# A change to a kernel

A Trainium2 kernel in raw Bass. Each change is traced through the code before it is run; then its result is given, and at the end why.

## The inputs

From the reference program:

~~~python
kernel_name = 'mk_perceiver_d1_seqx_r4_3c84a5'
~~~

The reference program's inputs, by name, type and shape:

~~~text
x: float32 [1, 128, 256]
ctx_1024: float32 [1, 12544, 256]
L0_xattn_Wq: float32 [256, 256]
L0_xattn_bq: float32 [256]
L0_xattn_Wk: float32 [256, 256]
L0_xattn_bk: float32 [256]
L0_xattn_Wv: float32 [256, 256]
L0_xattn_bv: float32 [256]
L0_xattn_Wo: float32 [256, 256]
L0_xattn_bo: float32 [256]
L0_attn_wg_w: float32 [256, 256]
L0_attn_wg_b: float32 [256]
L0_attn_wq_w: float32 [256, 256]
L0_attn_wq_b: float32 [256]
L0_attn_wk_w: float32 [256, 256]
L0_attn_wk_b: float32 [256]
L0_attn_wv_w: float32 [256, 256]
L0_attn_wv_b: float32 [256]
L0_attn_out_w: float32 [256, 256]
L0_attn_out_b: float32 [256]
L0_ffn_attn_norm_w: float32 [256]
L0_ffn_ffn_norm_w: float32 [256]
L0_ffn_wq: float32 [256, 256]
L0_ffn_wk: float32 [256, 256]
L0_ffn_wv: float32 [256, 256]
L0_ffn_wo: float32 [256, 256]
L0_ffn_router_w: float32 [256, 8]
L0_ffn_w1: float32 [8, 256, 512]
L0_ffn_w3: float32 [8, 256, 512]
L0_ffn_w2: float32 [8, 512, 256]
L0_ffn_freqs_cis: float32 [512, 16]
~~~

## The kernel

This version passes the check below. Parts that the changes do not touch are left out, as marked.

~~~python
from contextlib import ExitStack
import concourse.bass as bass
from concourse import mybir
F32 = mybir.dt.float32
F32R = mybir.dt.float32r
I32 = mybir.dt.int32
ALU = mybir.AluOpType
ACT = mybir.ActivationFunctionType
AX_X = mybir.AxisListType.X
P = 128
D = 256
DC = D // P
H = 16
HD = D // H
VW = HD + 1
PAIRS = H // 2
KEYS = 12544
BLOCKS = 7
CHUNKS = KEYS // P // BLOCKS
STEPS = CHUNKS // 2
HALF = CHUNKS // 2
GROUPS = 4
GH = H // GROUPS
EXPERTS = 8
INNER = 512
IC = INNER // P
SCALE = 0.25
MASKED = -4.0e9
EPS_LN, EPS_RMS, EPS_Z = 1e-5, 1e-6, 1e-6
WEIGHTS = ["xq", "xk", "xv", "xo", "aq", "ak", "av", "ag", "ao", "fq", "fk", "fv", "fo"]
BIASES = ["bxq", "bxk", "bxv", "bxo", "baq", "bak", "bav", "bag", "bao", "anw", "fnw"]
C_ID, C_BM, C_CA, C_HM, C_MM, C_LT = 0, 128, 256, 384, 392, 408
C_N = C_LT + EXPERTS * EXPERTS
COUNTING = [
    "ch_ready",
    "cl_ready",
    "kv_done",
    "kvf_ready",
    "kh_ready",
    "kl_ready",
    "val_ready",
    "kt_done",
    "kt_ready",
    "mx_done",
    "mx_read",
    "curmax_ready",
    "mparts_ready",
    "mt_done",
    "qmat_ready",
    "qmat1_ready",
    "bmax_ready",
    "sc_done",
    "exp_ready",
    "pv_done",
    "part_ready",
]
ONCE = [
    "pool_setup", "dve_ident", "dve_pvzero", "act_wkvh", "dve_wkvl",
    "dve_xn", "pe_xnT", "dve_xnT", "pe_q", "dve_qparts", "pe_qT", "dve_qmat", "act_qmat",
    "dve_dmax", "act_bw", "pe_partT", "dve_partT_read",
    "dve_att", "pe_attT", "dve_attT", "pe_xo",
    "dve_a_xn", "pe_a_xnT", "dve_a_xnT", "pe_a_proj", "dve_a_neg", "dve_a_vg", "act_a_exp", "dve_a_qkv",
    "pe_a_qT", "pe_a_kv", "dve_a_kvr", "pe_a_num", "dve_a_out", "pe_a_outT", "dve_a_outT", "pe_a_o",
    "dve_c_xn", "pe_c_xnT", "dve_c_xnT", "pe_c_proj", "dve_c_qk", "pe_c_qkT", "dve_c_kbd",
    "pe_c_scores", "dve_c_sub", "act_c_exp", "pe_c_pT", "dve_c_pT", "act_c_pT", "pe_c_pv",
    "dve_c_oT", "pe_c_o", "dve_c_att", "pe_c_attT", "dve_c_attT", "pe_c_proj_o",
    "dve_m_t", "pe_m_tT", "dve_m_tT", "pe_m_logits", "dve_m_sub", "act_m_exp", "dve_m_w",
    "pe_m_h1", "pe_m_h3", "act_m_sig", "dve_m_g", "pe_m_gT", "act_m_gT", "pe_m_down", "pe_m_all",
    "dve_fin",
]
LOADS = ["ld_x", "ld_const", "ld_q", "ld_kv", "ld_ctx0", "ld_ctx1", "ld_small", "ld_experts0",
         "ld_experts1", "ld_experts2", "ld_experts3", "experts_loaded", "stored"]
def perceiver_layer(nc, dr, out):
    ctx = ExitStack()
    with ctx:
        def sb(name, shape, dt=F32):
            return ctx.enter_context(nc.sbuf_tensor(name, shape, dt))
        S = {n: ctx.enter_context(nc.semaphore(n)) for n in COUNTING + ONCE + LOADS + ["dve_chain"]}
        x = sb("x_in", [P, D])
        w = {n: sb("w_" + n, [P, DC, D]) for n in WEIGHTS}
        router = sb("router", [P, DC, EXPERTS])
        bias = sb("bias", [P, len(BIASES), D])
        const = sb("const", [P, C_N])
        freqs = sb("freqs", [P, HD])
        ident_r = sb("ident_r", [P, P], F32R)
        ones = sb("ones", [P, 1])
        parts = sb("parts", [P, BLOCKS + 1, GROUPS * P])
        bmax = sb("bmax", [P, BLOCKS, H])
        small = sb("small", [P, 512])
        xn = sb("xn", [P, D])
        xnT = sb("xnT", [P, DC, P])
        ARENA = 142 * 1024
        at = [(nc.sbuf_base + 31) // 32 * 32]
        arena_end = at[0] + ARENA
        sb("arena", [P, ARENA // 4])
        arena_start = at[0]
        def place(name, shape, dt=F32):
            size = 4
            for n in shape[1:]:
                size *= n
            h = nc.alloc_sbuf_tensor_at(name, shape, dt, offset=at[0])
            at[0] += (size + 31) // 32 * 32
            assert at[0] <= arena_end, (name, at[0] - arena_end)
            return h
        kT = place("kT", [P, STEPS, PAIRS, 2 * P], F32R)
        ctxT = place("ctxT", [P, CHUNKS, DC, P])
        kparts = [place(f"kparts{i}", [P, PAIRS, P], F32R) for i in range(2)]
        val = place("val", [P, CHUNKS, H, VW])
        cparts = [place(f"cparts{i}", [P, 2, DC, P], F32R) for i in range(2)]
        wkv = place("wkv", [P, 2, DC, 2 * D], F32R)
        kvf = [place(f"kvf{i}", [P, 2, D]) for i in range(2)]
        kbias = place("kbias", [P, 2, D])
        probs = [place(f"probs{i}", [P, GH, P]) for i in range(GROUPS)]
        qmat = place("qmat", [P, H, P], F32R)
        qparts = place("qparts", [P, H, 96], F32R)
        stepmax = place("stepmax", [P, STEPS, H])
        curmax = place("curmax", [P, H])
        maxparts = place("maxparts", [P, P], F32R)
        at[0] = arena_start
        w3 = place("w3", [P, EXPERTS, DC, INNER])
        w1 = place("w1", [P, EXPERTS, DC, INNER])
        w2 = place("w2", [P, EXPERTS, IC, D])
        ta = place("ta", [P, 2 * D])
        tb = place("tb", [P, 2 * D])
        tc = place("tc", [P, 2 * D])
        sm = place("sm", [P, H, P])
        pT = place("pT", [P, H, P])
        kbd = place("kbd", [P, DC, H // DC, P])
        oT = place("oT", [P, GROUPS, P])
        vaug = place("vaug", [P, H, VW])
        kvr = place("kvr", [P, DC, P + H // DC])
        x1, x2, xl, hres = (place(n, [P, D]) for n in ("x1", "x2", "xl", "hres"))
        fin = place("fin", [P, D])
        share = place("share", [P, EXPERTS, 1])
        B = [ctx.enter_context(nc.psum_tensor(f"bank{i}", [P, 512], F32)) for i in range(8)]
        kv_bank, kt_bank, mx_bank, sc_bank, pv_bank = B[0], B[1], B[2:4], B[4:7], B[7]
        ident = const[:, C_ID:C_ID + P]
        def kv_of(b, j):
            odd = j % 2 == 1 if isinstance(b, int) and b == 0 else j % CHUNKS == 1
            return sc_bank[2] if odd else kv_bank
        def bv(first, n=1):
            i = BIASES.index(first)
            return bias[:, i:i + n, :]
        def per_head(v, n):
            return v.unsqueeze(2).broadcast_to([v.shape[0], v.shape[1], n])
        def over_heads(v, n):
            return v.unsqueeze(1).broadcast_to([v.shape[0], n, v.shape[1]])
        block = ctx.enter_context(nc.Block())
        @block.sync
        def _(sp):
            def ctx_load(b, half):
                if not isinstance(b, int) or b > 0:
                    sp.wait_ge(S["cl_ready"], b * CHUNKS - CHUNKS + HALF * (half + 1))
                sp.dma_start(ctxT[:, HALF * half:HALF * (half + 1), :, :],
                             dr["ctxT"][b, half]).then_inc(S[f"ld_ctx{half}"], 16)
            def weight(name):
                return w[name][:, :, :], dr["w_" + name].rearrange("(c p) n -> p c n", p=P)
            sp.dma_start(x[:, :], dr["x"]).then_inc(S["ld_x"], 16)
            sp.dma_start(*weight("xk")).then_inc(S["ld_kv"], 16)
            sp.dma_start(*weight("xv")).then_inc(S["ld_kv"], 16)
            sp.dma_start(const[:, :], dr["const"]).then_inc(S["ld_const"], 16)
            sp.dma_start(*weight("xq")).then_inc(S["ld_q"], 16)
            sp.dma_start(bias[:, :, :].rearrange("p n d -> p (n d)"), dr["biases"].partition_broadcast(P)
# ... lines 164 to 169 left out
            sp.dma_start(freqs[:, :], dr["freqs"][0:P, :]).then_inc(S["ld_small"], 16)
            with sp.Fori(1, BLOCKS, 1) as b:
                ctx_load(b, 0)
                ctx_load(b, 1)
            sp.wait_ge(S["pv_done"], BLOCKS * CHUNKS * GROUPS)
            sp.wait_ge(S["part_ready"], BLOCKS + 1)
            for e in range(0, EXPERTS, 2):
                for big, name in ((w1, "w1"), (w3, "w3")):
# ... lines 178 to 191 left out
        def _(pool):
# ... lines 193 to 200 left out
            def context_low(b, j):
                n = b * CHUNKS + j
                pool.wait_ge(S["ch_ready"], n + 1)
                pool.tensor_tensor(cparts[j % 2][:, 1, :, :], ctxT[:, j % CHUNKS, :, :],
                                   cparts[j % 2][:, 0, :, :].bitcast(F32), ALU.subtract
                                   ).then_inc(S["cl_ready"], 1)
            def low_parts(n, i):
                pool.wait_ge(S["kh_ready"], n + 1)
                pool.tensor_tensor(
                    kparts[i][:, :, 32:64],
                    kvf[i][:, 0, :].rearrange("p (a c) -> p a c", c=32),
                    kparts[i][:, :, 0:32].bitcast(F32), ALU.subtract).then_inc(S["kl_ready"], 1)
            def values(b, j):
                if not isinstance(b, int) or b > 0:
                    pool.wait_ge(S["pv_done"], b * (CHUNKS * GROUPS) - (CHUNKS - j - 1) * GROUPS)
                pool.tensor_tensor(
                    val[:, j, :, 0:HD],
                    kvf[j % 2][:, 1, :].rearrange("p (h d) -> p h d", d=HD),
                    bv("bxv")[:, 0, :].rearrange("p (h d) -> p h d", d=HD), ALU.add).then_inc(S["val_ready"], 1)
            def first_steps():
                for s in range(STEPS):
                    low_parts(2 * s + 1, 1)
                    values(0, 2 * s)
                    values(0, 2 * s + 1)
                    context_low(0, 2 * s + 4)
                    low_parts(2 * s + 2, 0)
                    if s < STEPS - 1:
                        context_low(0, 2 * s + 5)
            def steps(b, last):
                for s in range(STEPS):
                    if s > 0:
                        values(b, 2 * s - 1)
                    low_parts(b * CHUNKS + 2 * s + 1, 1)
                    if not (last and s == STEPS - 1):
                        context_low(b, 2 * s + 3)
                    values(b, 2 * s)
                    if not (last and s == STEPS - 1):
                        low_parts(b * CHUNKS + 2 * s + 2, 0)
                    if not (last and s >= STEPS - 2):
                        context_low(b, 2 * s + 4)
                values(b, CHUNKS - 1)
# ... lines 242 to 244 left out
            context_low(0, 2)
            context_low(0, 3)
            first_steps()
            with pool.Fori(1, BLOCKS - 1, 1) as b:
                steps(b, False)
            steps(BLOCKS - 1, True)
        @block.scalar
        def _(act):
            def context_high(b, j):
                n = b * CHUNKS + j
                act.wait_ge(S[f"ld_ctx{j % CHUNKS // HALF}"], (b + j // CHUNKS) * 16 + 16)
                if not isinstance(b, int) or n >= 2:
                    act.wait_ge(S["kv_done"], n - 1)
                act.activation(cparts[j % 2][:, 0, :, :], ctxT[:, j % CHUNKS, :, :], ACT.Copy
                               ).then_inc(S["ch_ready"], 1)
            act.wait_ge(S["ld_kv"], 32)
            for i, name in enumerate(("xk", "xv")):
                last = act.activation(wkv[:, 0, :, i * D:(i + 1) * D], w[name][:, :, :], ACT.Copy)
            last.then_inc(S["act_wkvh"], 1)
            context_high(0, 0)
            context_high(0, 1)
            act.wait_ge(S["pe_qT"], GROUPS)
            for g in (1, 3):
                act.activation(qmat[0:96, GH * g:GH * (g + 1), :],
                               B[2 + g][0:96, :].rearrange("p (h q) -> p h q", q=P), ACT.Copy
                               ).then_inc(S["act_qmat"], 1)
            def high_parts(n, i):
                act.wait_ge(S["kvf_ready"], n + 1)
                if not isinstance(n, int) or n >= 2:
                    act.wait_ge(S["kt_done"], 2 * n - 2)
                for seg in (0, 2):
                    last = act.activation(kparts[i][:, :, 32 * seg:32 * seg + 32],
                                          kvf[i][:, 0, :].rearrange("p (a c) -> p a c", c=32), ACT.Copy)
                last.then_inc(S["kh_ready"], 1)
            def keys_out(j, u):
                act.wait_ge(S["kt_done"], 2 * j + u + 1)
                act.activation(kT[:, j // 2, 4 * u:4 * u + 4, (j % 2) * P:(j % 2 + 1) * P],
                               kt_bank[:, :].rearrange("p (a k) -> p a k", k=P), ACT.Copy).then_inc(S["kt_ready"], 1)
            def max_rows(b):
                for h in range(GH, 2 * GH):
                    if h == GH:
                        act.wait_ge(S["mt_done"], b * 2 + 2)
                    last = act.activation(qmat[96:P, h, :], mx_bank[1][96:P, 0:P], ACT.Copy,
                                          scale=const[96:P, C_MM + h:C_MM + h + 1])
                last.then_inc(S["qmat1_ready"], 1)
            def part_out(c):
                act.activation(parts[:, c, :], pv_bank[:, :], ACT.Copy).then_inc(S["part_ready"], 1)
            def exponential(c, k):
                n = c * (CHUNKS * GROUPS) + k
                act.wait_ge(S["sc_done"], n + 1)
                if k >= GROUPS:
                    act.wait_ge(S["pv_done"], n - (GROUPS - 1))
                act.activation(probs[k % GROUPS][:, :, :],
                               sc_bank[k % 3][:, :].rearrange("p (h q) -> p h q", q=P), ACT.Exp
                               ).then_inc(S["exp_ready"], 1)
            def first_steps():
                for s in range(STEPS):
                    high_parts(2 * s + 1, 1)
                    context_high(0, 2 * s + 4)
                    keys_out(2 * s, 0)
                    keys_out(2 * s, 1)
                    high_parts(2 * s + 2, 0)
                    keys_out(2 * s + 1, 0)
                    if s < STEPS - 1:
                        context_high(0, 2 * s + 5)
                    keys_out(2 * s + 1, 1)
                max_rows(0)
            def steps(b, last):
                for s in range(STEPS):
                    k = 8 * s
                    exponential(b - 1, k)
                    if s == 0:
                        part_out(b - 1)
                    exponential(b - 1, k + 1)
                    if s > 0:
                        exponential(b - 1, k + 2)
                    high_parts(b * CHUNKS + 2 * s + 1, 1)
                    if s == 0:
                        exponential(b - 1, k + 2)
                    exponential(b - 1, k + 3)
                    if not (last and s == STEPS - 1):
                        context_high(b, 2 * s + 3)
                    for i in range(4, 7):
                        exponential(b - 1, k + i)
                    if not (last and s == STEPS - 1):
                        high_parts(b * CHUNKS + 2 * s + 2, 0)
                    exponential(b - 1, k + 7)
                    if not (last and s >= STEPS - 2):
                        context_high(b, 2 * s + 4)
                max_rows(b)
            act.wait_ge(S["pool_setup"], 1)
            high_parts(0, 0)
            context_high(0, 2)
            context_high(0, 3)
            first_steps()
            with act.Fori(1, BLOCKS - 1, 1) as b:
                steps(b, False)
            steps(BLOCKS - 1, True)
            for k in range(CHUNKS * GROUPS):
                exponential(BLOCKS - 1, k)
                if k == 0:
                    part_out(BLOCKS - 1)
                if k == 1:
                    act.wait_ge(S["dve_dmax"], 1)
                    act.activation(bmax[:, :, :], bmax[:, :, :], ACT.Exp).then_inc(S["act_bw"], 1)
            act.wait_ge(S["pv_done"], BLOCKS * CHUNKS * GROUPS)
            part_out(BLOCKS)
            act.wait_ge(S["dve_a_neg"], 1)
            act.activation(tc[:, :], tc[:, :], ACT.Exp).then_inc(S["act_a_exp"], 1)
            act.wait_ge(S["dve_a_vg"], 1)
            act.activation(tb[:, D:2 * D], tb[:, D:2 * D], ACT.Exp, scale=-1.0).then_inc(S["act_a_exp"], 1)
            for g in range(GROUPS):
                act.wait_ge(S["dve_c_sub"], g + 1)
                for h in range(GH * g, GH * (g + 1)):
                    last = act.activation(sm[:, h, :], sm[:, h, :], ACT.Exp, scale=SCALE,
                                          bias=small[:, 48 + h:49 + h])
                last.then_inc(S["act_c_exp"], 1)
            for g in (1, 3):
                act.wait_ge(S["pe_c_pT"], g + 1)
                act.activation(pT[:, GH * g:GH * (g + 1), :],
                               B[g][:, :].rearrange("p (h q) -> p h q", q=P), ACT.Copy).then_inc(S["act_c_pT"], 1)
            act.wait_ge(S["dve_m_sub"], 1)
            act.activation(small[:, 8:16], small[:, 8:16], ACT.Exp).then_inc(S["act_m_exp"], 1)
            def sigmoid(e, i):
                act.wait_ge(S["pe_m_h1"], e + 1)
                if not isinstance(e, int) or e >= 2:
                    act.wait_ge(S["dve_m_g"], e - 1)
                act.activation(sig[i], B[i][:, :], ACT.Sigmoid).then_inc(S["act_m_sig"], 1)
            def gated_out(e, i):
                act.wait_ge(S["pe_m_gT"], e + 1)
                if not isinstance(e, int) or e >= 2:
                    act.wait_ge(S["pe_m_down"], e - 1)
                act.activation(gT[i], B[4 + i][:, :], ACT.Copy).then_inc(S["act_m_gT"], 1)
            sig = [sm[:, 4 * i:4 * i + 4, :].rearrange("p a b -> p (a b)") for i in range(2)]
            gT = [pT[:, 4 * i:4 * i + 4, :].rearrange("p a b -> p (a b)") for i in range(2)]
            sigmoid(0, 0)
            sigmoid(1, 1)
            gated_out(0, 0)
            with act.Fori(1, EXPERTS // 2, 1) as m:
                for i in range(2):
                    sigmoid(m * 2 + i, i)
                    gated_out(m * 2 + (i - 1), 1 - i)
            gated_out(EXPERTS - 1, 1)
        @block.tensor
        def _(pe):
            def transpose_d(src, bank, done):
                for c in range(DC):
                    last = pe.transpose(bank[:, c * P:(c + 1) * P], src[:, c * P:(c + 1) * P], ident)
                last.then_inc(S[done], 1)
            def project(srcT, names, bank):
                for i, name in enumerate(names):
                    for c in range(DC):
                        last = pe.matmul(bank[:, i * D:(i + 1) * D], srcT[:, c, :], w[name][:, c, :],
                                         start=(c == 0), stop=(c == DC - 1))
                return last
            def keys_values(b, j, some=None):
                n = b * CHUNKS + j
                products = [(a, v, c) for a, v in ((0, 0), (1, 0), (0, 1)) for c in range(DC)]
                if some != 1:
                    pe.wait_ge(S["cl_ready"], n + 1)
                    if isinstance(b, int) and b == 0:
                        if j >= 2:
                            pe.wait_ge(S["kvf_ready"], n - 1)
                    elif j % CHUNKS == 2:
                        pe.wait_ge(S["kvf_ready"], n - 1)
                    elif j != 1 and j != CHUNKS + 1 and j > 0:
                        pe.wait_ge(S["kvf_ready"], n)
                bank = kv_of(b, j)
                for i, (a, v, c) in enumerate(products):
                    if some is None or i // (len(products) // 2) == some:
                        last = pe.matmul(bank[:, :], cparts[j % 2][:, a, c, :], wkv[:, v, c, :],
                                         start=(i == 0), stop=(i == len(products) - 1))
                if some != 0:
                    last.then_inc(S["kv_done"], 1)
            pe.wait_ge(S["ld_const"], 16)
            pe.wait_ge(S["dve_xn"], 1)
            transpose_d(xn, B[0], "pe_xnT")
            pe.wait_ge(S["dve_xnT"], 1)
            pe.wait_ge(S["ld_q"], 32)
            project(xnT, ["xq"], B[1]).then_inc(S["pe_q"], 1)
            pe.wait_ge(S["dve_wkvl"], 2)
            keys_values(0, 0)
            pe.wait_ge(S["dve_qparts"], 1)
            pe.wait_ge(S["dve_ident"], 1)
            pe.wait_ge(S["pool_setup"], 1)
            for g in range(GROUPS):
                for h in range(GH):
                    last = pe.transpose(B[2 + g][0:96, h * P:(h + 1) * P].bitcast(F32R), qparts[:, GH * g + h, :],
                                        ident_r[:, :])
                last.then_inc(S["pe_qT"], 1)
            def turn_keys(b, j, u):
                n = b * CHUNKS + j
                if u == 0:
                    pe.wait_ge(S["kl_ready"], n + 1)
                if u == 1 or not isinstance(b, int) or n > 0:
                    pe.wait_ge(S["kt_ready"], 2 * n + u)
                for p in range(PAIRS // 2):
                    last = pe.transpose(kt_bank[:, p * P:(p + 1) * P].bitcast(F32R),
                                        kparts[j % 2][:, u * (PAIRS // 2) + p, :], ident_r[:, :])
                last.then_inc(S["kt_done"], 1)
            def max_scores(b, s, v):
                m = b * (8 * STEPS) + (8 * s + v)
                pe.wait_ge(S["kt_ready"], b * (2 * CHUNKS) + 4 * s + (3 if v < 4 else 4))
                if not isinstance(b, int) or m >= 2:
                    pe.wait_ge(S["mx_read"], m - 1)
                for a in range(2):
                    last = pe.matmul(mx_bank[v % 2][:, a * 2 * P:(a + 1) * 2 * P], qmat[0:96, 2 * v + a, :],
                                     kT[0:96, s, v, :], start=True, stop=True)
                last.then_inc(S["mx_done"], 1)
            def turn_max(b):
                pe.wait_ge(S["mparts_ready"], b * 2 + 2)
                for i in range(2):
                    pe.transpose(mx_bank[i][:, 0:P].bitcast(F32R), maxparts[:, :], ident_r[:, :]
                                 ).then_inc(S["mt_done"], 1)
            def scores(c, k, kv=True):
                for k in (k, k + 1):
                    n, g = c * (CHUNKS * GROUPS) + k, k % GROUPS
                    if k == 1:
                        pe.wait_ge(S["qmat1_ready"], c + 1)
                    elif k < GROUPS:
                        pe.wait_ge(S["qmat_ready"], c * (GROUPS - 1) + max(1, g))
                    if k >= 3:
                        pe.wait_ge(S["exp_ready"], n - 2)
                    elif k == 2 and kv:
                        pe.wait_ge(S["kvf_ready"], c * CHUNKS + CHUNKS + 2)
                    j = k // GROUPS
                    for i in range(2):
                        p = 2 * g + i
                        last = pe.matmul(sc_bank[k % 3][:, i * 2 * P:(i + 1) * 2 * P],
                                         kT[:, j // 2, p, (j % 2) * P:(j % 2 + 1) * P],
                                         qmat[:, 2 * p:2 * p + 2, :], start=True, stop=True)
                    last.then_inc(S["sc_done"], 1)
            def weighted_values(c, k):
                for k in (k, k + 1):
                    j, g = k // GROUPS, k % GROUPS
                    if k == 0:
                        pe.wait_ge(S["part_ready"], c + 1)
                    pe.wait_ge(S["exp_ready"], c * (CHUNKS * GROUPS) + k + 1)
                    if g == 0:
                        pe.wait_ge(S["val_ready"], c * CHUNKS + (j + 1))
                    for r in range(GH):
                        last = pe.matmul(pv_bank[32 * r:32 * r + VW, g * P:(g + 1) * P], val[:, j, GH * g + r, :],
                                         probs[g][:, r, :], start=(k == 0), stop=(j == CHUNKS - 1),
                                         skip_group_check=True)
                    last.then_inc(S["pv_done"], 1)
            def quarter(b, s, i, first, last):
                k = 8 * s + 2 * i
                if not first:
                    scores(b - 1, k)
                if i > 0:
                    turn_keys(b, 2 * s + i // 2, i % 2)
                if not first and k > 0:
                    weighted_values(b - 1, k - 2)
                if i == 0:
                    turn_keys(b, 2 * s, 0)
                ms, v = (s, 2 * i - 4) if i >= 2 else (s - 1, 2 * i + 4)
                if ms >= 0 and i != 2:
                    max_scores(b, ms, v)
                if i == 0 and (s > 0 or first):
                    keys_values(b, 2 * s + (3 if first else 1))
                if i == 2:
                    j = 2 * s + (4 if first else 2)
                    project = first or s > 0 and not (last and s == STEPS - 1)
                    if project:
                        keys_values(b, j, 0)
                    max_scores(b, ms, v)
                    if project:
                        keys_values(b, j, 1)
                if ms >= 0:
                    max_scores(b, ms, v + 1)
            def steps(b, first, last):
                for s in range(STEPS):
                    for i in range(4):
                        quarter(b, s, i, first, last)
                if not (first or last):
                    keys_values(b, CHUNKS + 1, 0)
                max_scores(b, STEPS - 1, 4)
                if not (first or last):
                    keys_values(b, CHUNKS + 1, 1)
                max_scores(b, STEPS - 1, 5)
                if not first:
                    weighted_values(b - 1, 8 * STEPS - 2)
                max_scores(b, STEPS - 1, 6)
                max_scores(b, STEPS - 1, 7)
                if not (first or last):
                    keys_values(b, CHUNKS + 2)
                turn_max(b)
            keys_values(0, 1)
            keys_values(0, 2)
            pe.wait_ge(S["dve_pvzero"], 1)
            pe.wait_ge(S["dve_qmat"], 2)
            pe.wait_ge(S["act_qmat"], 2)
            steps(0, True, False)
            with pe.Fori(1, BLOCKS - 1, 1) as b:
                steps(b, False, False)
            steps(BLOCKS - 1, False, True)
            def turn_part(b):
                pe.wait_ge(S["part_ready"], b + 2)
                if b >= 2:
                    pe.wait_ge(S["dve_partT_read"], b - 1)
                for g in range(GROUPS):
                    last = pe.transpose(B[b % 2][:, g * P:(g + 1) * P], parts[:, b + 1, g * P:(g + 1) * P], ident)
                last.then_inc(S["pe_partT"], 1)
            for k in range(0, 8 * STEPS, 2):
                scores(BLOCKS - 1, k, False)
                if k % 8 == 4 and k // 8 < BLOCKS - 1:
                    turn_part(k // 8)
                if k > 0:
                    weighted_values(BLOCKS - 1, k - 2)
            weighted_values(BLOCKS - 1, 8 * STEPS - 2)
            turn_part(BLOCKS - 1)
            pe.wait_ge(S["dve_att"], 1)
            transpose_d(xn, B[0], "pe_attT")
            pe.wait_ge(S["dve_attT"], 1)
            pe.wait_ge(S["ld_small"], 16 * (len(WEIGHTS) - 3 + 2))
            project(xnT, ["xo"], B[1]).then_inc(S["pe_xo"], 1)
            pe.wait_ge(S["dve_a_xn"], 1)
            transpose_d(xn, B[0], "pe_a_xnT")
            pe.wait_ge(S["dve_a_xnT"], 1)
            project(xnT, ["aq", "ak"], B[1]).then_inc(S["pe_a_proj"], 1)
            project(xnT, ["av", "ag"], B[2]).then_inc(S["pe_a_proj"], 1)
            pe.wait_ge(S["dve_a_qkv"], 1)
            transpose_d(ta, B[3], "pe_a_qT")
            pe.wait_ge(S["dve_a_vg"], 1)
            for c in range(DC):
                pe.matmul(B[4][:, c * D:c * D + P], ta[:, D + c * P:D + (c + 1) * P], tb[:, c * P:(c + 1) * P],
                          start=True, stop=True)
                last = pe.matmul(B[4][:, c * D + P:c * D + P + 1], ta[:, D + c * P:D + (c + 1) * P], ones[:, :],
                                 start=True, stop=True)
            last.then_inc(S["pe_a_kv"], 1)
            pe.wait_ge(S["dve_a_kvr"], 1)
            for c in range(DC):
                last = pe.matmul(B[5][:, c * D:c * D + P + H // DC], xnT[:, c, :], kvr[:, c, :], start=True, stop=True)
            last.then_inc(S["pe_a_num"], 1)
            pe.wait_ge(S["dve_a_out"], 1)
            transpose_d(xn, B[0], "pe_a_outT")
            pe.wait_ge(S["dve_a_outT"], 1)
            project(xnT, ["ao"], B[1]).then_inc(S["pe_a_o"], 1)
            pe.wait_ge(S["dve_c_xn"], 1)
            transpose_d(xn, B[0], "pe_c_xnT")
            pe.wait_ge(S["dve_c_xnT"], 1)
            project(xnT, ["fq", "fk"], B[1]).then_inc(S["pe_c_proj"], 1)
            project(xnT, ["fv"], B[2]).then_inc(S["pe_c_proj"], 1)
            pe.wait_ge(S["dve_c_qk"], 1)
            for c in range(2 * DC):
                last = pe.transpose(B[3][:, c * P:(c + 1) * P], ta[:, c * P:(c + 1) * P], ident)
            last.then_inc(S["pe_c_qkT"], 1)
            for c in range(DC):
                pe.wait_ge(S["dve_c_kbd"], c + 1)
                for u in range(2):
                    pe.matmul(B[4 + 2 * c + u][:, :], xnT[:, c, :], kbd[:, c, GH * u:GH * (u + 1), :],
                              start=True, stop=True).then_inc(S["pe_c_scores"], 1)
            for g in range(GROUPS):
                pe.wait_ge(S["act_c_exp"], g + 1)
                for h in range(GH):
                    last = pe.transpose(B[g][:, h * P:(h + 1) * P], sm[:, GH * g + h, :], ident)
                last.then_inc(S["pe_c_pT"], 1)
            pe.wait_ge(S["dve_c_pT"], 2)
            pe.wait_ge(S["act_c_pT"], 2)
            for g in range(GROUPS):
                for r in range(GH):
                    last = pe.matmul(B[4][32 * r:32 * r + VW, g * P:(g + 1) * P], vaug[:, GH * g + r, :],
                                     pT[:, GH * g + r, :], start=True, stop=True)
            last.then_inc(S["pe_c_pv"], 1)
            pe.wait_ge(S["dve_c_oT"], 1)
            for g in range(GROUPS):
                last = pe.transpose(B[5][:, g * P:(g + 1) * P], oT[:, g, :], ident)
            last.then_inc(S["pe_c_o"], 1)
# ... lines 613 to 622 left out
            def up1(m, i):
                e = m * 2 + i
                pe.wait_ge(S["experts_loaded"], m + 1)
                if not isinstance(e, int) or e >= 2:
                    pe.wait_ge(S["dve_m_g"], e - 1)
                for c in range(DC):
                    last = pe.matmul(B[i][:, :], xnT[:, c, :], w1[:, e, c, :], start=(c == 0), stop=(c == DC - 1))
                last.then_inc(S["pe_m_h1"], 1)
            def up3(m, i):
                e = m * 2 + i
                for c in range(DC):
                    last = pe.matmul(B[2 + i][:, :], xnT[:, c, :], w3[:, e, c, :], start=(c == 0), stop=(c == DC - 1))
                last.then_inc(S["pe_m_h3"], 1)
            def turn(e, i):
                pe.wait_ge(S["dve_m_g"], e + 1)
                if not isinstance(e, int) or e >= 2:
                    pe.wait_ge(S["act_m_gT"], e - 1)
                for k in range(IC):
                    last = pe.transpose(B[4 + i][:, k * P:(k + 1) * P], sm[:, 8 + 4 * i + k, :], ident)
                last.then_inc(S["pe_m_gT"], 1)
            def down(e, i, first, final):
                pe.wait_ge(S["act_m_gT"], e + 1)
                for k in range(IC):
                    last = pe.matmul(B[6][:, 0:D], pT[:, 4 * i + k, :], w2[:, e, k, :],
                                     start=(first and k == 0), stop=(final and k == IC - 1))
                last.then_inc(S["pe_m_down"], 1)
                if final:
                    return last
# ... lines 651 to 666 left out
        def _(dve):
            links = [0]
            def link(ins):
                links[0] += 1
                ins.then_inc(S["dve_chain"], 1)
                dve.wait_ge(S["dve_chain"], links[0])
            def rsqrt(v, minus_half_v, y, tmp):
                link(dve.tensor_scalar(tmp.bitcast(I32), v.bitcast(I32), 1, None, ALU.logical_shift_right))
                link(dve.tensor_scalar(y.bitcast(I32), tmp.bitcast(I32), -1.0, float(0x5F3759DF), ALU.mult, ALU.add))
                for _ in range(3):
                    link(dve.scalar_tensor_tensor(tmp, y, y, minus_half_v, ALU.mult, ALU.mult))
                    link(dve.scalar_tensor_tensor(y, tmp, 1.5, y, ALU.add, ALU.mult))
            def layernorm(dst, src):
                link(dve.bn_stats(small[:, 0:6], src))
                link(dve.bn_aggr(small[:, 6:8], small[:, 0:6]))
                dve.tensor_scalar(small[:, 10:11], small[:, 7:8], EPS_LN, -0.5, ALU.add, ALU.mult)
                link(dve.tensor_scalar(small[:, 11:12], small[:, 7:8], EPS_LN, None, ALU.add))
                rsqrt(small[:, 11:12], small[:, 10:11], small[:, 8:9], small[:, 9:10])
                return dve.tensor_scalar(dst, src, small[:, 6:7], small[:, 8:9], ALU.subtract, ALU.mult)
            def rmsnorm(dst, src, weight, tmp):
                link(dve.tensor_tensor(tmp, src, src, ALU.mult))
                link(dve.tensor_reduce(small[:, 0:1], tmp, AX_X, ALU.add))
                dve.tensor_scalar(small[:, 4:5], small[:, 0:1], -0.5 / D, -0.5 * EPS_RMS, ALU.mult, ALU.add)
                link(dve.tensor_scalar(small[:, 1:2], small[:, 0:1], 1.0 / D, EPS_RMS, ALU.mult, ALU.add))
                rsqrt(small[:, 1:2], small[:, 4:5], small[:, 2:3], small[:, 3:4])
                return dve.scalar_tensor_tensor(dst, src, small[:, 2:3], weight, ALU.mult, ALU.mult)
            def turned(dst, bank, pe_signal, signal):
                dve.wait_ge(S[pe_signal], 1)
                dve.tensor_copy(dst[:, :, :], bank[:, 0:D].rearrange("p (c n) -> p c n", n=P)).then_inc(S[signal], 1)
# ... lines 696 to 724 left out
            for g in (0, 2):
                dve.wait_ge(S["pe_qT"], g + 1)
                dve.tensor_copy(qmat[0:96, GH * g:GH * (g + 1), :],
                                B[2 + g][0:96, :].rearrange("p (h q) -> p h q", q=P)).then_inc(S["dve_qmat"], 1)
            def kv_out(b, j):
                n, i = b * CHUNKS + j, j % 2
                dve.wait_ge(S["kv_done"], n + 1)
                if not isinstance(n, int) or n >= 2:
                    dve.wait_ge(S["val_ready"], n - 1)
                    dve.wait_ge(S["kl_ready"], n - 1)
                dve.tensor_tensor(kvf[i][:, :, :], kv_of(b, j)[:, :].rearrange("p (s n) -> p s n", s=2),
                                  kbias[:, :, :], ALU.add).then_inc(S["kvf_ready"], 1)
            def keys_out(b, j, u):
                dve.wait_ge(S["kt_done"], b * (2 * CHUNKS) + (2 * j + u + 1))
                dve.tensor_copy(kT[:, j // 2, 4 * u:4 * u + 4, (j % 2) * P:(j % 2 + 1) * P],
                                kt_bank[:, :].rearrange("p (a k) -> p a k", k=P)).then_inc(S["kt_ready"], 1)
            def step_max(b, s, v):
                dve.wait_ge(S["mx_done"], b * (8 * STEPS) + (8 * s + v + 1))
                dve.tensor_reduce(stepmax[:, s, 2 * v:2 * v + 2],
                                  mx_bank[v % 2][:, :].rearrange("p (a k) -> p a k", a=2), AX_X, ALU.max
                                  ).then_inc(S["mx_read"], 1)
            def block_max(b):
                dve.wait_ge(S["mx_read"], b * (8 * STEPS) + 8 * STEPS)
                dve.tensor_reduce(curmax[:, :], stepmax[:, :, :].rearrange("p s h -> p h s"), AX_X, ALU.max
                                  ).then_inc(S["curmax_ready"], 1)
                dve.wait_ge(S["curmax_ready"], b + 1)
                dve.tensor_scalar(maxparts[:, 96:96 + H], curmax[:, :], -1.0, None, ALU.mult
                                  ).then_inc(S["mparts_ready"], 1)
                dve.wait_ge(S["mparts_ready"], b * 2 + 1)
                dve.scalar_tensor_tensor(maxparts[:, 96 + H:P], curmax[:, :], -1.0,
                                         maxparts[:, 96:96 + H].bitcast(F32), ALU.mult, ALU.subtract
                                         ).then_inc(S["mparts_ready"], 1)
                dve.tensor_scalar(bmax[:, b, :], curmax[:, :], 1.0, None, ALU.mult).then_inc(S["bmax_ready"], 1)
            def max_rows(b, g):
                if g == 0:
                    dve.wait_ge(S["mt_done"], b * 2 + 1)
                dve.tensor_tensor(qmat[96:P, GH * g:GH * (g + 1), :],
                                  over_heads(mx_bank[0][96:P, 0:P], GH),
                                  per_head(const[96:P, C_MM + GH * g:C_MM + GH * (g + 1)], P), ALU.mult
                                  ).then_inc(S["qmat_ready"], 1)
            def quarter(b, s, i, first, last):
                if not first:
                    keys_out(b, 2 * s + i // 2, i % 2)
                ms, v = (s, 2 * i - 4) if i >= 2 else (s - 1, 2 * i + 4)
                if ms >= 0 and i != 2:
                    step_max(b, ms, v)
                if i == 0 and (s > 0 or first):
                    kv_out(b, 2 * s + (2 if first else 1))
                if i == 2:
                    step_max(b, ms, v)
                    if not (last and s == STEPS - 1):
                        kv_out(b, 2 * s + (3 if first else 2))
                if ms >= 0:
                    step_max(b, ms, v + 1)
            def steps(b, first, last):
                for s in range(STEPS):
                    for i in range(4):
                        quarter(b, s, i, first, last)
                for v in range(4, 8):
                    step_max(b, STEPS - 1, v)
                block_max(b)
                if not (first or last):
                    kv_out(b, CHUNKS + 1)
                for g in (0, 2, 3):
                    max_rows(b, g)
            kv_out(0, 0)
            kv_out(0, 1)
            steps(0, True, False)
            with dve.Fori(1, BLOCKS - 1, 1) as b:
                steps(b, False, False)
            steps(BLOCKS - 1, False, True)
            dve.wait_ge(S["bmax_ready"], BLOCKS)
            link(dve.tensor_reduce(small[:, 16:32], bmax[:, :, :].rearrange("p b h -> p h b"), AX_X, ALU.max))
            dve.tensor_tensor(bmax[:, :, :], bmax[:, :, :], over_heads(small[:, 16:32], BLOCKS), ALU.subtract
                              ).then_inc(S["dve_dmax"], 1)
            dve.wait_ge(S["act_bw"], 1)
            merged = parts[:, 0, 0:H * VW].rearrange("p (h v) -> p h v", v=VW)
            piece = small[:, 224:224 + H * VW].rearrange("p (h v) -> p h v", v=VW)
            for b in range(BLOCKS):
                dve.wait_ge(S["pe_partT"], b + 1)
                bank = B[b % 2][:, :].rearrange("p (h v) -> p h v", v=32)[:, :, 0:VW]
                ins = dve.tensor_tensor(merged if b == 0 else piece, bank, per_head(bmax[:, b, :], VW), ALU.mult)
                ins.then_inc(S["dve_partT_read"], 1)
                dve.wait_ge(S["dve_partT_read"], b + 1)
# ... lines 809 to 876 left out
            for c in range(DC):
                dve.tensor_tensor(kbd[:, c, :, :], over_heads(B[3][:, D + c * P:D + (c + 1) * P], H // DC),
                                  per_head(const[:, C_HM:C_HM + H // DC], P), ALU.mult).then_inc(S["dve_c_kbd"], 1)
            for g in range(GROUPS):
                s4 = sm[:, GH * g:GH * (g + 1), :]
                dve.wait_ge(S["pe_c_scores"], g + 1)
                link(dve.tensor_tensor(s4, B[4 + g][:, :].rearrange("p (h k) -> p h k", k=P),
                                       over_heads(const[:, C_CA:C_CA + P], GH), ALU.add))
                link(dve.tensor_reduce(small[:, 16 + GH * g:16 + GH * (g + 1)], s4, AX_X, ALU.max))
                dve.tensor_scalar(small[:, 48 + GH * g:48 + GH * (g + 1)], small[:, 16 + GH * g:16 + GH * (g + 1)],
                                  -SCALE, None, ALU.mult).then_inc(S["dve_c_sub"], 1)
            for g in (0, 2):
                dve.wait_ge(S["pe_c_pT"], g + 1)
                dve.tensor_copy(pT[:, GH * g:GH * (g + 1), :],
                                B[g][:, :].rearrange("p (h q) -> p h q", q=P)).then_inc(S["dve_c_pT"], 1)
            dve.wait_ge(S["pe_c_pv"], 1)
# ... lines 893 to 905 left out
            E = EXPERTS
# ... lines 907 to 926 left out
            def gated(e, i):
                sig = sm[:, 4 * i:4 * i + 4, :].rearrange("p a b -> p (a b)")
                g = sm[:, 8 + 4 * i:12 + 4 * i, :].rearrange("p a b -> p (a b)")
                dve.wait_ge(S["act_m_sig"], e + 1)
                if not isinstance(e, int) or e >= 2:
                    dve.wait_ge(S["pe_m_gT"], e - 1)
                dve.tensor_tensor(sig, sig, B[i][:, :], ALU.mult).then_inc(S["dve_m_w"], 1)
                dve.wait_ge(S["dve_m_w"], e + 1)
                dve.wait_ge(S["pe_m_h3"], e + 1)
                dve.scalar_tensor_tensor(g, sig, share[:, e, :], B[2 + i][:, :], ALU.mult, ALU.mult
                                         ).then_inc(S["dve_m_g"], 1)
# ... lines 938 to 944 left out
MATRICES = {"w_xq": ("L0_xattn_Wq", True), "w_xk": ("L0_xattn_Wk", True), "w_xv": ("L0_xattn_Wv", True),
# ... lines 946 to 950 left out
VECTORS = {"bxq": "L0_xattn_bq", "bxk": "L0_xattn_bk", "bxv": "L0_xattn_bv", "bxo": "L0_xattn_bo",
           "baq": "L0_attn_wq_b", "bak": "L0_attn_wk_b", "bav": "L0_attn_wv_b", "bag": "L0_attn_wg_b",
           "bao": "L0_attn_out_b", "anw": "L0_ffn_attn_norm_w", "fnw": "L0_ffn_ffn_norm_w"}
def constants(np):
    c = np.zeros((P, C_N), np.float32)
    i = np.arange(P)
    c[:, C_ID:C_ID + P] = np.eye(P)
    c[:, C_BM:C_BM + P] = i[:, None] // HD == i[None, :] // HD
    c[:, C_CA:C_CA + P] = np.where(i[:, None] >= i[None, :], 0.0, MASKED)
    c[:, C_HM:C_HM + P // HD] = i[:, None] // HD == np.arange(P // HD)[None, :]
    c[96:, C_MM:C_MM + H] = np.arange(32)[:, None] % H == np.arange(H)[None, :]
    e = np.arange(EXPERTS)
    c[:, C_LT:] = (e[None, :] < e[:, None]).reshape(1, -1)
    return c
def kernel(**inputs):
# ... lines 966 to 969 left out
    arrays = {"x": np.asarray(inputs["x"]).reshape(P, D), "const": constants(np)}
    c = np.asarray(inputs["ctx_1024"]).reshape(BLOCKS, 2, HALF, P, DC, P)
    arrays["ctxT"] = c.transpose(0, 1, 5, 2, 4, 3).reshape(BLOCKS, 2, P, HALF * DC * P)
    for name, (given, turned) in MATRICES.items():
        a = np.asarray(inputs[given])
        arrays[name] = a.T if turned else a
    arrays["biases"] = np.concatenate([np.asarray(inputs[VECTORS[name]]) for name in BIASES])
    arrays = {n: np.ascontiguousarray(a) for n, a in arrays.items()}
    dr = {n: nc.dram_tensor(f"in_{n}", a.shape, mybir.dt.from_np(a.dtype), kind="ExternalInput").ap()
          for n, a in arrays.items()}
    out = nc.dram_tensor("out", (P, D), F32, kind="ExternalOutput").ap()
# ... lines 981 to 984 left out
~~~

## The check

Each version is built for the chip and then run in the instruction-level simulator with its race detector on. The run must end, and the outputs must be finite and agree with the reference within bounds. A version can fail by a data race, a semaphore race, a deadlock, NaN or inf, wrong values, a read of memory that it has not written, or a refusal by the build. The simulator fills memory that was never written with NaN and refuses most reads of bytes that still belong to an earlier tile.

## Change 1, to the kernel above

~~~diff
--- before.py
+++ after.py
@@ -21,6 +21,7 @@
 HALF = CHUNKS // 2
 GROUPS = 4
 GH = H // GROUPS
+PROBS = 6
 EXPERTS = 8
 INNER = 512
 IC = INNER // P
@@ -89,7 +90,7 @@
         small = sb("small", [P, 512])
         xn = sb("xn", [P, D])
         xnT = sb("xnT", [P, DC, P])
-        ARENA = 142 * 1024
+        ARENA = 146 * 1024
         at = [(nc.sbuf_base + 31) // 32 * 32]
         arena_end = at[0] + ARENA
         sb("arena", [P, ARENA // 4])
@@ -110,7 +111,7 @@
         wkv = place("wkv", [P, 2, DC, 2 * D], F32R)
         kvf = [place(f"kvf{i}", [P, 2, D]) for i in range(2)]
         kbias = place("kbias", [P, 2, D])
-        probs = [place(f"probs{i}", [P, GH, P]) for i in range(GROUPS)]
+        probs = [place(f"probs{i}", [P, GH, P]) for i in range(PROBS)]
         qmat = place("qmat", [P, H, P], F32R)
         qparts = place("qparts", [P, H, 96], F32R)
         stepmax = place("stepmax", [P, STEPS, H])
@@ -292,9 +293,9 @@
             def exponential(c, k):
                 n = c * (CHUNKS * GROUPS) + k
                 act.wait_ge(S["sc_done"], n + 1)
-                if k >= GROUPS:
-                    act.wait_ge(S["pv_done"], n - (GROUPS - 1))
-                act.activation(probs[k % GROUPS][:, :, :],
+                if k >= PROBS:
+                    act.wait_ge(S["pv_done"], n - (PROBS - 1))
+                act.activation(probs[k % PROBS][:, :, :],
                                sc_bank[k % 3][:, :].rearrange("p (h q) -> p h q", q=P), ACT.Exp
                                ).then_inc(S["exp_ready"], 1)
             def first_steps():
@@ -475,7 +476,7 @@
                                          qmat[:, 2 * p:2 * p + 2, :], start=True, stop=True)
                     last.then_inc(S["sc_done"], 1)
             def weighted_values(c, k):
-                for k in (k, k + 1):
+                for k in range(k, k + 4):
                     j, g = k // GROUPS, k % GROUPS
                     if k == 0:
                         pe.wait_ge(S["part_ready"], c + 1)
@@ -484,7 +485,7 @@
                         pe.wait_ge(S["val_ready"], c * CHUNKS + (j + 1))
                     for r in range(GH):
                         last = pe.matmul(pv_bank[32 * r:32 * r + VW, g * P:(g + 1) * P], val[:, j, GH * g + r, :],
-                                         probs[g][:, r, :], start=(k == 0), stop=(j == CHUNKS - 1),
+                                         probs[k % PROBS][:, r, :], start=(k == 0), stop=(j == CHUNKS - 1),
                                          skip_group_check=True)
                     last.then_inc(S["pv_done"], 1)
             def quarter(b, s, i, first, last):
@@ -493,8 +494,8 @@
                     scores(b - 1, k)
                 if i > 0:
                     turn_keys(b, 2 * s + i // 2, i % 2)
-                if not first and k > 0:
-                    weighted_values(b - 1, k - 2)
+                if not first and k > 0 and i % 2 == 0:
+                    weighted_values(b - 1, k - 4)
                 if i == 0:
                     turn_keys(b, 2 * s, 0)
                 ms, v = (s, 2 * i - 4) if i >= 2 else (s - 1, 2 * i + 4)
@@ -523,7 +524,7 @@
                     keys_values(b, CHUNKS + 1, 1)
                 max_scores(b, STEPS - 1, 5)
                 if not first:
-                    weighted_values(b - 1, 8 * STEPS - 2)
+                    weighted_values(b - 1, 8 * STEPS - 4)
                 max_scores(b, STEPS - 1, 6)
                 max_scores(b, STEPS - 1, 7)
                 if not (first or last):
@@ -549,9 +550,9 @@
                 scores(BLOCKS - 1, k, False)
                 if k % 8 == 4 and k // 8 < BLOCKS - 1:
                     turn_part(k // 8)
-                if k > 0:
-                    weighted_values(BLOCKS - 1, k - 2)
-            weighted_values(BLOCKS - 1, 8 * STEPS - 2)
+                if k > 0 and k % 4 == 0:
+                    weighted_values(BLOCKS - 1, k - 4)
+            weighted_values(BLOCKS - 1, 8 * STEPS - 4)
             turn_part(BLOCKS - 1)
             pe.wait_ge(S["dve_att"], 1)
             transpose_d(xn, B[0], "pe_attT")
~~~

### Trace

**Step 1. The diff by hunk.**
- `PROBS = 6` is a new constant.
- `ARENA` goes from 142 to 146 KiB, an SBUF reservation.
- `probs` goes from 4 to 6 buffers of `[P, GH, P]`. `qmat`, `qparts`, `stepmax`, `curmax` and `maxparts` move up 4096 bytes.
- `exponential`: slot `k % PROBS`, and `pv_done` awaited at `n - 5` from `k >= 6`.
- `weighted_values`: four values of k per call, reading `probs[k % PROBS]`.
- `quarter`: called only for even i, with `k - 4`.
- End of `steps`: `8 * STEPS - 4`.
- Last-block loop: called at `k % 4 == 0`, then once more for 52.

**Step 2. Constants and coverage.** CHUNKS = 98/7 = 14, STEPS = 7, and there are 56 values of k per block. In `quarter`, even i gives k = 8s or 8s+4, so calls start at 0, 4, ..., 48 for k = 4, 8, ..., 52. The end call covers 52..55. The last-block loop reaches k = 54, so its calls start at 0..48, and then 52 follows. Each k occurs once in order, giving 56 `pv_done` increments per block and 392 in all, which matches `BLOCKS * CHUNKS * GROUPS`.

**Step 3. Do slots match within a block?** Exponential k writes slot k % 6. The reader waits for `exp_ready` at c*56+k+1 and reads the same slot. Slot reuse for k = 6 waits for `pv_done >= c*56+1`, which is the product for k = 0. For k = 29 the wait is c*56+24, the product for 23, and 23 % 6 = 5 = 29 % 6. For k = 55 it is c*56+50, the product for 49, and both use slot 1. Reuse inside a block is ordered.

**Step 4. Does the block boundary break, since 56 % 6 = 2?** k restarts at slot 0 with no `pv_done` wait for k = 0..5. The previous readers are 54, 55, 50, 51, 52, 53 for slots 0..5. Each exponential still waits for `sc_done >= n + 1`. PE issues `weighted_values(b - 1, 8 * STEPS - 4)` at the end of `steps`, ahead of `scores(b, 0)` in the next pass or in the final loop. The Trainium skill's TensorE page states that MATMULs start and complete in program order, so that `sc_done` increment follows every earlier product. k = 4 and 5, which newly lack a wait, are covered the same way.

**Step 5. Can PE and ACT lock?** In the quarter at k = 8s, `scores` for k+1 needs exp(k-2), which needs the product for k-8; that was issued by the call starting at k-8. The quarter at 8s+2 needs exp(8s), hence product 8s-6, already issued at quarter 8s-4. The quarter at 8s+4 needs exp(8s+2), hence product 8s-4, issued at quarter 8s. The call for 8s..8s+3 then needs exp(8s+3), hence product 8s-3, also issued at quarter 8s.

At block start, exp 0..5 need no product and exp 6 needs product 0, issued at quarter 4. The old exp 6 needed product 2, also at quarter 4. For exp 8s+4 the new need is 8s-2 (quarter 8s), while the old need was 8s (quarter 8s+2). No exponential waits for a later PE quarter than before, so the `high_parts` and `context_high` calls interleaved on ACT are not held longer. In the tail, scores 55 needs exp 52, hence product 46, issued at k = 48. The cycle does not form.

**Step 6. Other users of `pv_done`.** Pool `values(b, j)` waits for b*56 - (13-j)*4, that is, all products of chunk j in block b-1. Product 4j+3 was issued at quarter 4j+4 and still is. The `val_ready` wait moves from quarter 4j+2 to 4j+4, later on PE, so the producer is under less pressure. For j = 13, both orders issue product 55 in the end call.

**Step 7. PSUM.** `start=(k == 0)` remains only on the block's first k. Its four matmuls use output partitions 0, 32, 64 and 96, one quadrant each, and so clear each quadrant once. Later k write other columns, or accumulate. `part_out(b-1)` copies `pv_bank` after exponential 0 of that block, hence after the previous products by the order in step 4; product 0 waits for `part_ready >= c + 1`. That wait now sits at quarter 4 but still stands directly before product 0. Score banks keep k % 3 and the `exp_ready >= n - 2` wait.

**Step 8. Tail waits.** `turn_part(0)` at k = 4 needs `part_ready` 2. `turn_part(5)` at k = 44 needs 7, reached by `part_out(6)` after exp 0. `turn_part(2)` needs `dve_partT_read` 1, which follows `act_bw`, given by ACT after exp 1. None of these depends on the moved products.

**Step 9. Arena bytes.** kT 57344, ctxT 14336, kparts 8192, val 15232, cparts 4096, wkv 8192, kvf 4096, kbias 2048: sum 113536. New probs 12288, qmat 8192, qparts 6144, stepmax 448, curmax 64, maxparts 512: end 141184, below 149504. The second layout ends at 138400.

**Step 10. SBUF total.** 149504 + x 1024 + weights 26624 + router 64 + bias 11264 + const 1888 + freqs 64 + ident_r 512 + ones 32 + parts 16384 + bmax 448 + small 2048 + xn 1024 + xnT 1024 = 211904. The Trainium skill's SBUF page gives about 208 KiB usable. The margin is about 900 bytes, small but positive; a builder reserve above that is not visible.

**Step 11. Does shifted `qmat` meet a late buffer too early?** It now spans 125824..134016, over `kbd`, `oT`, `vaug`, `kvr` and the start of `x1`; the last three formerly lay over `qparts`, which dies early. Pool's printed program ends with `steps`. ACT's tail before `dve_a_neg` writes only `probs`, `bmax` and `parts`. Printed DVE lines after `steps`, up to the last `pe_partT` wait, write `small`, `bmax`, `parts`. Code after the last `pe_partT` wait follows all scores in PE order. The expert tensors occupy 0..98304, whose old occupants did not move. DVE lines 809 to 876 and sync lines 178 to 191 are partly left out and give no printed conflict.

**Step 12. Forecast.** The riskiest new access is the write of `probs[k % PROBS]` for k < 6 across blocks, with an unaligned ring. It is closed by `act.wait_ge(S["sc_done"], n + 1)`, together with the end call preceding the next scores. Remaining doubt lies in the margin of about 900 bytes and the hidden lines. The version is expected to pass.

Verdict before the run: it passes the check (chance of passing: 90 in 100).

### Result

The version failed with a data race.

~~~text
PsumBankConflict: PSUM bank conflict (core 0): PE WRITE(bank6) and the earlier Activation READ(bank6) both use PSUM bank 6, partitions 0-31, and nothing orders them: the earlier instruction is Activation instruction #177 and engine PE is only synchronized with Activation instructions through #176.
Prior Instruction I-1127 : ACT Activation wait:S[pv_done]>=R[Activation_tmp_1071] out=[dt.float32@probs5_65_set:[[512, 128], [1, 512]]] in=[dt.float32@bank6_set:[[512, 128], [1, 512]], 0, 1, 0] func=ActivationFunctionType.Exp  update:S[exp_ready]++1
Current Instruction I-3473 :  PE Matmult wait:S[cl_ready]>=R[PE_tmp_3470] out=[dt.float32@bank6_set:[[512, 128], [1, 512]]] in=[dt.float32r@wkv_56_set:[[2048, 128], [1, 512]], dt.float32r@cparts1_55_set:[[512, 128], [1, 128]]] start_tensor_calc=True stop_tensor_calc=False tile_size=(128, 128) tile_position=(0, 0) 
~~~

## Trying a fix

`bank6` is `sc_bank[2]`, which `kv_of` also gives to `keys_values(b, CHUNKS + 1, 0)`, the PE write waiting on `cl_ready`. Activation #177 reads it into `probs5`: with 53 % 3 = 2 and 53 % 6 = 5, it is exponential 53. `keys_values` skips `kvf_ready` for this j, and score 55 waits only for 53 exponentials, thus through 52, Activation #176. Formerly the quarter at k = 54 called `weighted_values(b - 1, 52)`, whose k = 53 waited for exponential 53. The added `and i % 2 == 0` drops that call; the end call comes after the projection. A repair can make PE await exponential 53 before this projection: (b - 1) * 56 + 54 = b * 56 - 2. A direct wait keeps the groups of four; no other printed projection reuses this bank after scores.

~~~diff
--- before.py
+++ after.py
@@ -519,4 +519,5 @@
                         quarter(b, s, i, first, last)
                 if not (first or last):
+                    pe.wait_ge(S["exp_ready"], b * (CHUNKS * GROUPS) - 2)
                     keys_values(b, CHUNKS + 1, 0)
                 max_scores(b, STEPS - 1, 4)
~~~

The wait counts exponentials 0..53 of block b - 1, so the last reader of `sc_bank[2]` finishes before PE overwrites it. It adds no cycle: exponential 53 needs score 53 and product 47, both issued by the quarter at k = 52, and ACT runs it before the following `high_parts`. The old order demanded it even earlier. Score banks 0 and 1 remain covered by the end call. Hidden lines and the SBUF margin of about 900 bytes leave some risk. Chance of passing: 91 in 100.

The patched version passed the check.

The run confirms that awaiting exponential 53 before the projection removes the conflict and that no other fault shows; the patched version was not run on a chip. The patch cures the fault with exactly the count needed and keeps six buffers and groups of four. It holds that projection, and what PE issues after it, until exponential 53 has finished; before change 1 the wait of product 53 did this from an earlier place. The wait could also stand inside `keys_values`, in a branch for `j == CHUNKS + 1` in blocks after the first, since block 0 projects that j as well and has no exponentials before it.

## Why change 1 failed

The Trainium skill's PSUM page gives the rule: two engines in one bank and quadrant at the same time raise `PSUM_COLLISION`, and colliding reads mostly return wrong data. Before the change, the `exp_ready` wait of product 53 stood ahead of the projection in PE's order. The matmul could also overwrite scores not yet read. On a chip the results could be wrong if the two overlap (not run).

The trace in hindsight. Step 7 went wrong. It closed the score banks with "Score banks keep k % 3 and the `exp_ready >= n - 2` wait", as if only `scores` wrote them. The line `return sc_bank[2] if odd else kv_bank` shows a second writer, and no step visited `kv_of` or the `keys_values(b, CHUNKS + 1, 0)` call.

Step 2 noted that products 52..55 now come in the end call, but no step asked what the removed call at k = 54 had been ordering. Listing the PE waits up to that projection would have shown 53 as the highest `exp_ready` count relative to the block, against the 54 needed.

Step 5 checked whether waits could deadlock, not what their later position left unordered. Step 4's order through `sc_done` holds for the `probs` slots but says nothing about bank 6. The margin of about 900 bytes that step 12 doubted was enough for the patched version to pass.

To carry over. When a change delays or batches calls that contain semaphore waits, list every later instruction on that engine up to the wait's new place, and check whether any of them, in particular one borrowing a PSUM bank through a helper such as `kv_of`, relied on that wait.
